# A change to a kernel

A Trainium2 kernel in raw Bass. Each change is traced through the code before it is run; then its result is given, and at the end why.

## The inputs

From the reference program:

~~~python
kernel_name = 'mk_sandwich_d2_jaxref_r8_7d4318'
~~~

The reference program's inputs, by name, type and shape:

~~~text
L0_attn_hidden_states: float32 [4, 256, 512]
L0_attn_W_in: float32 [2048, 512]
L0_attn_conv_w: float32 [1024, 4]
L0_attn_conv_b: float32 [1024]
L0_attn_W_x: float32 [64, 1024]
L0_attn_W_dt: float32 [1024, 32]
L0_attn_b_dt: float32 [1024]
L0_attn_A_log: float32 [1024, 16]
L0_attn_D: float32 [1024]
L0_attn_W_out: float32 [512, 1024]
L0_ffn_gate_w: int32 [1376, 512]
L0_ffn_gate_s: float32 [1376]
L0_ffn_up_w: int32 [1376, 512]
L0_ffn_up_s: float32 [1376]
L0_ffn_down_w: int32 [512, 1376]
L0_ffn_down_s: float32 [512]
L1_attn_Wq: float32 [4096, 512]
L1_attn_Wkr: float32 [512, 512]
L1_attn_Wdk: float32 [512, 512]
L1_attn_Wupk: float32 [512, 512]
L1_attn_Wupv: float32 [1024, 512]
L1_attn_Wo: float32 [512, 4096]
L1_ffn_w1: float32 [1792, 512]
L1_ffn_mean_w1: float32 [1792, 512]
L1_ffn_w2: float32 [512, 1792]
L1_ffn_mean_w2: float32 [512, 1792]
L1_ffn_w3: float32 [1792, 512]
L1_ffn_mean_w3: float32 [1792, 512]
~~~

## The kernel

This version passes the check below. Parts that the changes do not touch are left out, as marked.

~~~python
import numpy as np
import concourse.bass as bass
from concourse import mybir
F32 = mybir.dt.float32
F32R = mybir.dt.float32r
I32 = mybir.dt.int32
ALU = mybir.AluOpType
ACT = mybir.ActivationFunctionType
AX_X = mybir.AxisListType.X
P = 128
BATCH, SEQ, DM = 4, 256, 512
TOK = BATCH * SEQ
TT = TOK // P
KM = DM // P
HALF = 512
D_IN, N_ST, K_CONV, RANK = 1024, 16, 4, 32
KI = D_IN // P
NX = RANK + 2 * N_ST
# ... lines 19 to 21 left out
HEADS, GROUPS, HD = 32, 8, 128
HPG = HEADS // GROUPS
QT = SEQ // P
# ... lines 25 to 38 left out
KB = 1024
class Places:
    def __init__(self, nc, tag, start, end):
        self.nc, self.tag, self.at, self.end = nc, tag, start, end
    def __call__(self, name, shape, dt=F32):
# ... lines 44 to 48 left out
class Stretches:
    def __init__(self, nc, *stretches):
        self.places = [Places(nc, f"stretch{i}", a, b) for i, (a, b) in enumerate(stretches)]
    def __call__(self, name, shape, dt=F32):
        size = int(np.prod(shape[1:])) * 4
        for p in self.places:
            if p.at + size <= p.end:
                return p(name, shape, dt)
        raise ValueError(f"no room for {name}")
# ... lines 58 to 66 left out
def at_least(eng, sem, value):
    if isinstance(value, int) and value <= 0:
        return
    eng.wait_ge(sem, value)
# ... lines 71 to 82 left out
def f32(ap):
    return ap.bitcast(F32)
# ... lines 85 to 88 left out
def load_inputs(nc, M, x_in, consts):
    signals = Signals(nc)
    loaded = signals("inputs_loaded")
    made = signals("small_consts_made")
    with nc.Block() as block:
# ... lines 94 to 101 left out
        @block.gpsimd
        def _(pool):
            nc.gpsimd.memset(M.half[:, :], -0.5).then_inc(made, 1)
            nc.gpsimd.memset(M.ones[:, :], 1.0).then_inc(made, 1)
# ... lines 106 to 112 stand in the diff
    split_w, split_wl = sem("w_hi"), sem("w_lo")
    gated, h_hi, h_lo = sem("hidden_gated"), sem("hidden_hi"), sem("hidden_lo")
    h_first = sem("hidden_first")
    next_in, next_hi, next_lo = sem("next_weights_in"), sem("next_weights_hi"), sem("next_weights_lo")
    y_ready, scaled = sem("y_ready"), sem("y_scaled")
# ... lines 118 to 122 left out
    ahead_in, x_in = sem("ahead_in"), [sem(f"x_in{i}") for i in range(len(x_loads))]
    transposed, x_hi, x_lo, stored = sem("transposed"), sem("x_hi"), sem("x_lo"), sem("stored")
    if proj:
        if halves is None:
            wh, wl = [[place(f"{n}{k}", [P, DM], F32R)[:, :] for k in range(K)] for n in ("wh", "wl")]
        else:
# ... lines 129 to 134 stand in the diff
    xn = [place(f"xn{i}", [P, DM]) for i in range(2)]
    ident = M.const[:, C_ID:C_ID + P]
    ps_y = [M.ps[:, 2 * i + 1, :] for i in range(2)]
# ... lines 138 to 143 stand in the diff
        return ps_y[s]
    def x_of(t):
        return M.x[:, t, :]
    with nc.Block() as block:
        @block.sync
        def _(sp):
            for i, (_, dst, src) in enumerate(x_loads):
                sp.dma_start(dst, src).then_inc(x_in[i], 16)
            for i, (dst, src) in enumerate(ahead):
                sp.dma_start(dst, src).then_inc(next_in if i < len(next_split) else ahead_in, 16)
            for t in range(TT if store else 0):
                sp.wait_ge(x_new, t + 1)
                sp.dma_start(last_out[t * P:(t + 1) * P, :], M.x[:, t, :]).then_inc(stored, 16)
            if store:
                sp.wait_ge(stored, 16 * TT)
            if ahead:
                at_least(sp, next_in, 16 * len(next_split))
                sp.wait_ge(ahead_in, 16 * (len(ahead) - len(next_split)))
        @block.tensor
        def _(pe):
            def next_product(i):
                bank, split, hi, lo = next_products[i]
                pe.wait_ge(next_hi, split + 1)
                pe.wait_ge(next_lo, split + 1)
                at_least(pe, x_lo, TT // 2)
                for k in range(KM):
                    for j, (w, x) in enumerate(((hi, M.xh), (hi, M.xl), (lo, M.xh))):
                        nc.tensor.matmul(M.ps[:, bank, :], w(k), x[:, k, 0:HALF], start=(k == 0 and j == 0),
                                         stop=(k == KM - 1 and j == 2))
            def transposes(t, s):
                at_least(pe, xn_ready, t + 1)
                at_least(pe, x_lo, t - 1)
                for c in range(KM):
# ... lines 177 to 183 stand in the diff
                            pe.wait_ge(h_hi, 1)
                        nc.tensor.matmul(ps_y[s], hh[s][:, k, :], wh[k], start=(k == 0), stop=False)
                    for k in range(K):
                        nc.tensor.matmul(ps_y[s], hh[s][:, k, :], wl[k], start=False, stop=False)
                    pe.wait_ge(h_lo, 1)
                    for k in range(K):
# ... lines 190 to 205 stand in the diff
                if not store and t >= lag:
                    transposes(t - lag, (t - lag) % 2)
            for t in range(TT + (0 if store else lag)):
                step(t, t % 2)
            for i in range(2, len(next_products)):
                next_product(i)
# ... lines 212 to 218 stand in the diff
                    src = hg[s][:, :, :]
                nc.scalar.activation(hh[s][:, :, :], src, ACT.Copy).then_inc(h_hi, 1)
            def x_high(t, s):
                at_least(act, transposed, t + 1)
                nc.scalar.activation(M.xh[:, :, cols(t, P)], ps_t[s].rearrange("p (c q) -> p c q", c=KM), ACT.Copy).then_inc(x_hi, 1)
            def y_norm(t, s):
                act.wait_ge(y_shift, t + 1)
                nc.scalar.activation(ps_y[s], ps_y[s], ACT.Identity, scale=small[:, s, 9:10],
                                     bias=small[:, s, 10:11]).then_inc(y_normed, 1)
            def x_norm(t, s):
                act.wait_ge(x_shift, t + 1)
                at_least(act, transposed, t - 1)
# ... lines 231 to 237 stand in the diff
                if proj and not store and 0 <= t - 1 < TT:
                    x_norm(t - 1, 1 - s)
                if proj and t < TT:
                    y_norm(t, s)
                if 0 <= t - 2 < len(next_split):
# ... lines 243 to 249 stand in the diff
                hidden_hi(0, 0)
                for k in range(K):
                    nc.scalar.activation(wh[k], w_raw[:, k, :], ACT.Copy).then_inc(split_w, 1)
# ... lines 253 to 255 left out
        def _(pool):
            def gating(t, s):
                if gate is not None and t < TT:
                    at_least(pool, h_lo, t - 1)
                    nc.gpsimd.tensor_tensor(hg[s][:, :, :], hidden(t, s), gate(t, s),
# ... lines 261 to 268 stand in the diff
                nc.gpsimd.tensor_tensor(small[:, s, out:out + 1], small[:, s, col:col + 1], M.half[:, :],
                                        ALU.pow).then_inc(done, 1)
            to_new = 0 if proj or norm_only else 1
            def step(t, s):
                if not norm_only and t < TT:
                    rstd(y_var, y_rstd, 9, t, s, 8)
                if proj and t + 2 < TT:
                    hidden_low(t + 2, s)
                if not store and 0 <= t - to_new < TT:
# ... lines 278 to 284 stand in the diff
                    hidden_low(0, 0)
                else:
                    pool.wait_ge(h_lo, 1)
# ... lines 288 to 292 left out
        def _(dve):
            def x_norm(t, s):
                at_least(dve, x_rstd, t + 1)
                at_least(dve, transposed, t - 1)
                nc.vector.tensor_scalar(xn[s][:, :], x_of(t), small[:, s, 22:23], small[:, s, 25:26],
                                        ALU.subtract, ALU.mult).then_inc(xn_ready, 1)
            def x_low(t, s):
                dve.wait_ge(x_hi, t + 1)
                nc.vector.tensor_tensor(M.xl[:, :, cols(t, P)], ps_t[s].rearrange("p (c q) -> p c q", c=KM),
# ... lines 302 to 308 stand in the diff
                    at_least(dve, scaled, t + 1)
                nc.vector.bn_stats(small[:, s, 0:6], y).then_inc(y_stats, 1)
                at_least(dve, y_stats, t + 1)
# ... lines 312 to 324 left out
            def add_y(t, s):
                at_least(dve, y_normed, t + 1)
                nc.vector.tensor_tensor(x_of(t), ps_y[s], x_of(t), ALU.add).then_inc(x_new, 1)
            def residual(t, s):
                at_least(dve, y_rstd, t + 1)
                at_least(dve, x_new, t)
                nc.vector.tensor_scalar(tmp[:, :], y_of(t, s), small[:, s, 6:7], small[:, s, 9:10],
                                        ALU.subtract, ALU.mult).then_inc(y_normed, 1)
# ... lines 333 to 348 left out
            def step_proj(t):
# ... lines 350 to 360 left out
                if 0 <= t - 3 < len(next_split):
                    raw, hi, lo = next_split[t - 3]
                    dve.wait_ge(next_hi, t - 2)
                    nc.vector.tensor_tensor(lo, raw, f32(hi), ALU.subtract).then_inc(next_lo, 1)
            def step(t):
                if not norm_only and t < TT:
                    y_moments_of(t, t % 2)
                if not (store or norm_only) and 0 <= t - to_norm < TT:
                    x_norm(t - to_norm, (t - to_norm) % 2)
                if 0 <= t - to_new < TT:
                    if not norm_only:
                        residual(t - to_new, (t - to_new) % 2)
                    if not store:
                        x_moments_of(t - to_new, (t - to_new) % 2)
                if norm_only and 0 <= t - to_norm < TT:
# ... lines 376 to 382 stand in the diff
                for k in range(K):
                    dve.wait_ge(split_w, k + 1)
                    nc.vector.tensor_tensor(wl[k], w_raw[:, k, :], f32(wh[k]), ALU.subtract).then_inc(split_wl, 1)
            for t in range(TT + max(to_norm, to_low)):
                if proj:
# ... lines 388 to 391 left out
def widen_phase(nc, tag, M, place, F, kind, raw_dram, base_dram=None, hidden=None,
                x_conv=None, gate=None, scales=None, coeff=None, second=None, diff=None, raw=None, base=None, ahead=(), next_w=None, begun=None):
    signals = Signals(nc)
    sem = lambda n: signals(f"{tag}_{n}")
# ... lines 396 to 402 left out
    WC = 2 * KM * P
    RC = WC + DM if kind == "diff" else WC
    done = 0 if begun is None else 2
    if begun is None:
        wh = [place(f"wh{i}", [P, 2, KM, P], F32R) for i in range(2)]
        wl = [place(f"wl{i}", [P, 2, KM, P], F32R) for i in range(2)]
    else:
        wh, wl = begun
# ... lines 411 to 415 left out
        at, held = place.at, F * DM * 4
# ... lines 417 to 419 left out
        place.at = at + held
# ... lines 421 to 423 left out
        M.next_halves = [next_wh[:, k, :] for k in range(F)], [next_wl[:, k, :] for k in range(F)]
        M.next_range = at, at + held
# ... lines 426 to 430 left out
    ps = [[M.ps[:, 4 * s + 2 * a:4 * s + 2 * a + 2, :].rearrange("p a c -> p (a c)") for a in range(2)] for s in range(2)]
    with nc.Block() as block:
        @block.sync
        def _(sp):
# ... lines 435 to 450 left out
            for dst, src in ahead:
                sp.dma_start(dst, src).then_inc(ahead_in, 16)
            if ahead:
                sp.wait_ge(ahead_in, 16 * len(ahead))
# ... lines 455 to 475 left out
        def _(act):
            def prepare(f, s):
                if kind == "diff":
# ... lines 479 to 481 left out
                    src = full[s][:, 0:WC]
                else:
                    at_least(act, raw_in[s], (f - s) * 8)
                    src = raw[s][:, 0:WC]
# ... lines 486 to 497 left out
            def step(f, s):
# ... lines 499 to 504 left out
                if kind == "ssm":
                    at_least(act, prod, 2 * f + 1)
                    at_least(act, first_done, f - 1)
                    nc.scalar.activation(mid[s][:, :], ps[s][0], ACT.Identity, bias=M.vec[:, bass.ds(f + V_CB, 1)],
                                         scale=M.vec[:, bass.ds(f * K_CONV + V_CW + K_CONV - 1, 1)]).then_inc(tap, 1)
# ... lines 510 to 515 left out
                else:
# ... lines 517 to 520 left out
                    nc.scalar.activation(m[:, :], ps[s][0], ACT.Silu, scale=sc).then_inc(first_done, 1)
# ... lines 522 to 532 left out
        def _(pool):
            def lows(f, s):
# ... lines 535 to 537 left out
                src = full[s][:, 0:WC] if kind == "diff" else raw[s][:, 0:WC]
                nc.gpsimd.tensor_tensor(flat(wl[s]), src, f32(flat(wh[s])), ALU.subtract).then_inc(w_lo, 1)
            def difference(f, s):
                at_least(pool, raw_in[s], (f - s) * 16)
                at_least(pool, w_lo, f - 1)
                nc.gpsimd.tensor_tensor(full[s][:, :], raw[s][:, :], base[s][:, :], ALU.subtract).then_inc(w_diff, 1)
            def step(f, s):
# ... lines 545 to 548 left out
                if diff is not None and exists(f, N_SUMS):
                    at_least(pool, d_in[s], (f - s) * 48 + 96)
                    for a in range(3):
                        nc.gpsimd.tensor_tensor(dw[s][:, a, :], dw[s][:, a, :], dm[s][:, a, :], ALU.subtract).then_inc(d_sub, 1)
# ... lines 553 to 558 left out
        def _(dve):
            def int_lows(f, s):
                at_least(dve, w_hi, f + 1 - done)
                nc.vector.tensor_tensor(flat(wl[s]), raw[s][:, :], f32(flat(wh[s])), ALU.subtract).then_inc(w_lo, 1)
            def next_lows(f):
                for k in rows_at[f]:
                    dve.wait_ge(next_hi, k + 1)
                    nc.vector.tensor_tensor(next_wl[:, k, :], next_raw[:, k, :], f32(next_wh[:, k, :]), ALU.subtract).then_inc(next_lo, 1)
            def whole(f, s):
                at_least(dve, w_sign, f + 1)
                for a, lo, hi in ((0, 0, WC // 2), (1, WC // 2, WC), (2, WC, RC)):
                    src = full[s][:, lo:hi]
# ... lines 571 to 573 left out
            def step(f, s):
# ... lines 575 to 580 left out
                if kind == "ssm":
                    m = mid[s][:, :].rearrange("p (b t) -> p b t", b=BATCH)
                    src = ps[s][0].rearrange("p (b t) -> p b t", b=BATCH)
# ... lines 584 to 588 left out
                else:
# ... lines 590 to 592 left out
                    nc.vector.scalar_tensor_tensor(hidden[:, bass.ds(f, 1), :].rearrange("p a c -> p (a c)"), ps[s][1],
# ... lines 594 to 596 left out
                    if done and diff is not None and isinstance(f, int) and f >= 7:
# ... lines 598 to 601 left out
                int_lows(0, 0)
            paired_steps(dve, F, step, tail=tail)
            if kind != "ssm":
                dve.wait_ge(second_done, F)
# ... lines 606 to 612 stand in the diff
    NT = NC * PAIRS
    OWN_AT = (1, 4)
    BANK, DECAY = (0, 1, 2, 3, 0, 4, 2, 3, 1, 4, 0, 3, 2, 4), (0, 1, 2, 0, 1, 2, 0, 1, 2, 3, 0, 1, 2, 3)
    CW = NC * SEQ
# ... lines 617 to 622 stand in the diff
    inflow_pool, inflow_pe, decayed, scanned = sem("inflow_pool"), sem("inflow_pe"), sem("decayed"), sem("scanned")
    decayed_first, y_copied, y_back = sem("decayed_first"), sem("y_copied"), sem("y_back")
    weighted, weighted_pool = sem("weighted"), sem("weighted_pool")
    summed, summed_pool, finished, skip_ready = sem("summed"), sem("summed_pool"), sem("finished"), sem("skip_ready")
    gated = sem("gated")
# ... lines 628 to 648 left out
    halves = [slice(h * HALF, (h + 1) * HALF) for h in range(2)]
# ... lines 650 to 659 left out
    ps_y = M.ps[:, 7, 0:SEQ]
# ... lines 661 to 674 left out
    def scans_by(s, p):
        return s * (PAIRS + 1) + p + 2
# ... lines 677 to 686 left out
    with nc.Block() as block:
        @block.sync
        def _(sp):
            def rows(b, dst, n, k):
                return dst, bc_dram[b:b + 1, n:n + k, :].broadcast_to((P, k, SEQ))
            def load(b):
                sp.wait_ge(inflow_pool, b * KI)
                sp.dma_start(*rows(b, bm[:, :, :], 0, NC)).then_inc(b_in, 16)
                for h in range(SLOTS):
                    sp.wait_ge(weighted_pool, b * KI * SLOTS - 2 + h)
                    sp.dma_start(*rows(b, cm[:, 4 * h:4 * h + 4, :], N_ST + 4 * h, 4)).then_inc(c_in[h], 16)
                    if h < OWN:
                        sp.wait_ge(weighted, b * KI * OWN - 1 + h)
                        n = 4 * SLOTS + NC * h
                        sp.dma_start(*rows(b, cm[:, n:n + NC, :], N_ST + n, NC)).then_inc(c_own_in[h], 16)
            sp.wait_ge(normed, 2)
            for b in range(BATCH):
                sp.dma_start(bc_dram[b, :, :], ssm[RANK:NX, b * SEQ:(b + 1) * SEQ]).then_inc(stored, 16)
            sp.wait_ge(stored, 16 * BATCH)
            sp.dma_start(bm[:, :, :], bc_dram[0:1, 0:NC, :].broadcast_to((P, NC, SEQ))).then_inc(bm_in, 16)
# ... lines 707 to 715 stand in the diff
            def drive(s, r):
                at_least(pool, u_flipped, s - 1)
                nc.gpsimd.tensor_tensor(u[r], flat_dt[:, cols(s, SEQ)], flat_x[:, cols(s, SEQ)], ALU.mult).then_inc(u_ready, 1)
            def inflow(s, r, b):
                at_least(pool, b_in, b * 16)
                at_least(pool, summed_pool, (s - 2) * SLOTS + 1)
                pool.wait_ge(u_ready, s + 1)
                nc.gpsimd.tensor_tensor(by_state(half_slot(r, 0)), bm[:, :, :],
                                        u[r].rearrange("p (a t) -> p a t", a=1).broadcast_to((P, NC, SEQ)),
                                        ALU.mult).then_inc(inflow_pool, 1)
            def gating(s):
                pool.wait_ge(finished, s + 1)
                nc.gpsimd.tensor_tensor(flat_x[:, cols(s, SEQ)], flat_x[:, cols(s, SEQ)], flat_gate[:, cols(s, SEQ)],
                                        ALU.mult).then_inc(gated, 1)
            def weigh(s, r, h, b):
# ... lines 731 to 734 left out
                pool.wait_ge(scanned, scans_by(s, (0, 3, 6)[h]))
                nc.gpsimd.tensor_tensor(slot[h][r], slot[h][r], weights(4 * h, 4), ALU.mult).then_inc(weighted_pool, 1)
# ... lines 737 to 766 left out
            pool.wait_ge(gated, TILES)
        @block.scalar
        def _(act):
            def keep(s):
                act.wait_ge(summed_pool, (s + 1) * SLOTS)
                at_least(act, y_back, s)
                nc.scalar.activation(y_kept, ps_y, ACT.Copy).then_inc(y_copied, 1)
            def finish(s):
                act.wait_ge(y_back, s + 1)
                nc.scalar.activation(flat_x[:, cols(s, SEQ)], ps_back, ACT.Copy).then_inc(finished, 1)
            def turn(s, r):
                act.wait_ge(u_flipped, s + 1)
                nc.scalar.activation(ut[r], ps_u, ACT.Copy).then_inc(u_turned, 1)
            def skip(s, r):
                nc.scalar.activation(xd[r], flat_x[:, cols(s, SEQ)], ACT.Identity,
                                     scale=M.vec[:, bass.ds(s + V_D, 1)]).then_inc(skip_ready, 1)
            def decays(s, bank, first, signal):
                for n in range(NC):
                    ins = nc.scalar.activation(by_state(bank)[:, n, 1:SEQ], flat_dt[:, bass.ds(s * SEQ + 1, SEQ - 1)], ACT.Exp,
                                               scale=M.vec[:, bass.ds(s * N_ST + V_AL + first + n, 1)])
                ins.then_inc(signal, 1)
            def decay_start(s):
                at_least(act, scanned, scans_by(s - 1, -1))
                decays(s, decay_first, 0, decayed_first)
            def decay_pair(s, r, p):
                at_least(act, scanned, scans_by(*last_use(DECAY, s, r, p)))
                decays(s, decay_of(r, p), STATES_OF[p], decayed)
            def diagonals(b, p):
                if not isinstance(p, int) or p < PAIRS:
                    at_least(act, inflow_pe, (b - 1) * KI * PAIRS)
                    for t in range(QT):
                        for n in range(NC):
# ... lines 799 to 804 stand in the diff
                    first = isinstance(s, int) and s == 0
                    last = final(b, r, switch)
                    decay_pair(s, r, 3)
# ... lines 808 to 815 left out
                        finish(s - 1)
                    if not last:
                        decay_start(s + 1)
# ... lines 819 to 824 stand in the diff
            def magnitude(i):
                h, f = i // KI, i % KI
                act.wait_ge(pre, i + 1)
# ... lines 828 to 836 left out
            def root(h):
                act.wait_ge(eps_added, h + 1)
                nc.scalar.activation(sq[:, halves[h]], sq[:, halves[h]], ACT.Sqrt).then_inc(rooted, 1)
            nc.scalar.activation(M.vec[:, V_AL:V_D], M.vec[:, V_AL:V_D], ACT.Exp).then_inc(a_exp, 1)
            for h in range(2):
                act.wait_ge(raw_ready, h + 1)
                nc.scalar.activation(sq[:, halves[h]], ps_x[:, halves[h]], ACT.Square).then_inc(squared, 1)
                nc.scalar.activation(raw[:, halves[h]], ps_x[:, halves[h]], ACT.Copy).then_inc(kept, 1)
# ... lines 845 to 851 left out
            for i in range(KI, PIECES):
                if i == KI + 2:
                    act.wait_ge(b_flipped, 1)
                    nc.scalar.activation(b_turned[:, :].rearrange("p (i n) -> p i n", n=NT), ps_b[:, :, B_OWN:B_OWN + NT],
                                         ACT.Copy).then_inc(b_kept, 1)
# ... lines 857 to 861 left out
            for i, f in enumerate(LOG_ORDER):
# ... lines 863 to 868 left out
            turn(0, 0)
            act.wait_ge(dt_done, KI)
            decay_start(0)
# ... lines 872 to 877 stand in the diff
        def _(dve):
            def recur_first(s, r):
                dve.wait_ge(inflow_pool, s + 1)
                dve.wait_ge(decayed_first, s + 1)
                nc.vector.tensor_tensor_scan(half_slot(r, 0), decay_first, half_slot(r, 0), 0.0, ALU.mult, ALU.add).then_inc(scanned, 1)
            def recur(s, r, p):
                dve.wait_ge(inflow_pe, s * PAIRS + p + 1)
                dve.wait_ge(decayed, s * PAIRS + p + 1)
                out = state_of(r, p)
                if p in slot_of:
                    h = slot_of[p] // 2
                    at_least(dve, summed_pool, (s - (2 if h == 0 else 1)) * SLOTS + h + 1)
                    out = half_slot(r, slot_of[p])
                nc.vector.tensor_tensor_scan(out, decay_of(r, p), state_of(r, p), 0.0, ALU.mult, ALU.add).then_inc(scanned, 1)
# ... lines 892 to 894 left out
            def weigh(s, r, i):
                dve.wait_ge(scanned, scans_by(s, OWN_AT[i]))
                nc.vector.tensor_tensor(own[i], state_of(r, OWN_AT[i]), weights(4 * SLOTS + NC * i, NC), ALU.mult).then_inc(weighted, 1)
# ... lines 898 to 920 left out
            def mean_eps(h):
                dve.wait_ge(mean_ready, h + 1)
                nc.vector.tensor_scalar(sq[:, halves[h]], ps_m[:, halves[h]], RMS_EPS, None, ALU.add).then_inc(eps_added, 1)
            def normalise(h):
                dve.wait_ge(rooted, h + 1)
                nc.vector.reciprocal(sq[:, halves[h]], sq[:, halves[h]]).then_inc(inverse, 1)
                dve.wait_ge(inverse, h + 1)
                dve.wait_ge(kept, h + 1)
                nc.vector.tensor_tensor(ssm[0:NX, halves[h]], raw[:, halves[h]], sq[:, halves[h]], ALU.mult).then_inc(normed, 1)
# ... lines 930 to 940 left out
            for i, f in enumerate(LOG_ORDER):
# ... lines 942 to 944 left out
            dve.wait_ge(dt_done, KI)
            dve.wait_ge(cm_in, 16)
            for d in [decay_first] + decay:
# ... lines 948 to 953 stand in the diff
                pe.wait_ge(u_ready, s + 1)
                at_least(pe, u_turned, s)
                at_least(pe, finished, s - 2)
                for t in range(QT):
                    mm = nc.tensor.transpose(ps_u[:, t * P:(t + 1) * P], u[r][:, t * P:(t + 1) * P], ident)
                mm.then_inc(u_flipped, 1)
            def inflow(s, r, p, b):
                if p == 0:
                    at_least(pe, diag_made, b * PAIRS)
# ... lines 963 to 981 left out
            def slot_sums(s, r, h):
                pe.wait_ge(weighted_pool, s * SLOTS + h + 1)
# ... lines 984 to 991 left out
            def back(s):
                pe.wait_ge(y_copied, s + 1)
                at_least(pe, finished, s)
                pe.wait_ge(u_turned, min(s + 3, TILES) if isinstance(s, int) else s + 3)
# ... lines 996 to 1025 left out
            def mean(h):
                pe.wait_ge(squared, h + 1)
                nc.tensor.matmul(ps_m[:, halves[h]], block_mean[:, :], sq[:, halves[h]], start=True, stop=True).then_inc(mean_ready, 1)
# ... lines 1029 to 1037 left out
            for i in range(PIECES):
# ... lines 1039 to 1049 left out
                nc.tensor.matmul(ps_dt[i % 4], wdt[:, f * P:(f + 1) * P], ssm[:, halves[h]], start=True, stop=True).then_inc(pre, 1)
            pe.wait_ge(b_kept, 1)
            flip(0, 0)
            pe.wait_ge(diag_first, QT)
            inflow(0, 0, 0, 0)
# ... lines 1055 to 1064 stand in the diff
    sem = lambda n: signals(f"kv_{n}")
    R = ROPE_HALF
    NF, VC = 3 * KM, GROUPS * HD
    BUFS = 4
# ... lines 1069 to 1072 left out
    RING = 3
# ... lines 1074 to 1081 left out
    split = len(items) - RING
# ... lines 1083 to 1085 left out
    ps = [M.ps[:, 2 * s:2 * s + 2, :].rearrange("p a c -> p (a c)") for s in range(BUFS)]
# ... lines 1087 to 1092 left out
    with nc.Block() as block:
        @block.sync
        def _(sp):
            for it, (kind, i) in enumerate(items):
# ... lines 1097 to 1099 left out
                src, dst = (w_kv[:, i * KM * P:(i + 1) * KM * P], raw[it % RING][:, 0:KM * P]) if kind == "step" else (w_v[:, i, :], raw[it % RING][:, :])
                sp.dma_start(dst, src).then_inc(raw_in[it % RING], 16)
            sp.wait_ge(w_lo, split)
# ... lines 1103 to 1106 left out
        def _(pe):
# ... lines 1108 to 1123 left out
            nc.tensor.matmul(M.ps[:, 7, 0:3], M.ones[:, :], M.row_sums[:, :], start=True, stop=True).then_inc(total, 1)
# ... lines 1125 to 1139 left out
            pe.wait_ge(w_lo, split)
# ... lines 1141 to 1151 left out
        def _(act):
            def high(it):
# ... lines 1154 to 1157 left out
                src, hi, _ = weight(it)
                nc.scalar.activation(hi, src, ACT.Copy).then_inc(w_hi, 1)
            def evacuate(f):
                act.wait_ge(prod, f + 1)
                src = ps[f % BUFS]
                if f >= NF:
                    if f == NF + TT // 2:
                        act.wait_ge(rotated, 4 * KM)
                    nc.scalar.activation(V[:, f - NF, :], src, ACT.Copy).then_inc(v_kept, 1)
                elif kinds[f] == "latent":
                    nc.scalar.activation(ch[:, f, :], src, ACT.Copy).then_inc(c_hi, 1)
# ... lines 1169 to 1188 left out
        def _(pool):
            def low(it):
                pool.wait_ge(w_hi, it - RING + 1)
                src, hi, lo = weight(it)
# ... lines 1193 to 1207 left out
        def _(dve):
# ... lines 1209 to 1218 left out
            for f in range(NF):
                src = ps[f % BUFS]
# ... lines 1221 to 1236 left out
def attention_mlp_phase(nc, M, place, raw, wqh, wql, K, V, acc, wq, wo, w_mlp, b_mlp, hidden, down, mid,
                        mw_raw, mw_base, mwh, mwl, xn, down_halves):
    signals = Signals(nc)
    sem = lambda n: signals(f"att_{n}")
# ... lines 1241 to 1258 left out
    prod, gated, kept = sem("mlp_products"), sem("mlp_gated"), sem("mlp_hidden_kept")
# ... lines 1260 to 1262 left out
    WC = 2 * KM * P
# ... lines 1264 to 1306 left out
    with nc.Block() as block:
# ... lines 1308 to 1482 left out
        def _(act):
# ... lines 1484 to 1547 left out
            def gate(f):
# ... lines 1549 to 1875 left out
def program(nc, D, out, stop_after=None, taps=None):
    M = type("Memory", (), {})()
    M.ps = nc.alloc_psum_tensor("psum", [P, 8, HALF], F32)
    base = (nc.sbuf_base + 31) // 32 * 32
    end = nc.sbuf_usable_end // 32 * 32
    resident = Places(nc, "res", base, base + 6 * KB)
    M.const = resident("const", [P, C_END])
    M.ones = resident("ones", [P, P])
    M.half = resident("half", [P, 1])
    M.diff_sums = resident("diff_sums", [P, 3, N_SUMS])
    M.row_sums = resident("row_sums", [P, 3])
    M.coeff = resident("coeff", [P, 3])
    z = resident.at
    at = lambda tag, kb: Places(nc, tag, z + kb * KB, end)
    M.x = at("tok", 0)("x", [P, TT, DM])
    opnd = at("opnd", 16)
    M.xh, M.xl = opnd("xh", [P, KM, TOK], F32R), opnd("xl", [P, KM, TOK], F32R)
    M.scratch32 = at("scratch", 16)("s", [P, 8 * TOK])
    mamba = at("ssm", 48)
    x_conv = mamba("x_conv", [P, BATCH, KI * SEQ])
    gate = mamba("gate", [P, BATCH, KI * SEQ])
    dt = mamba("dt", [P, BATCH, KI * SEQ])
    M.vec = mamba("vec", [P, V_END])
    free = (mamba.at - z + KB - 1) // KB
    par = at("par", free)
    wx, wdt, block_mean = par("wx", [P, KI, NX]), par("wdt", [P, D_IN]), par("block_mean", [NX, NX])
    ssm_in = at("in", free + 8)
    in_raw = [ssm_in(f"raw{i}", [P, 2 * KM * P]) for i in range(2)]
    w_res = at("w_out", 116)("w", [P, KI, DM])
    scan_places = at("scan", free + 19)
    bm, cm = scan_places("bm", [P, 2, SEQ]), scan_places("cm", [P, N_ST, SEQ])
    b_turned = scan_places("b_turned", [P, TT * (N_ST - 2)])
    diag = scan_places("diag", [P, QT, N_ST - 2, P]), at("diag_odd", free)("diag", [P, QT, N_ST - 2, P])
    more_decay = [at("decays", free + 15 + 2 * i)(f"decay{i}", [P, HALF]) for i in range(2)]
    top = 190
    gu = at("gu", top)
# ... lines 1912 to 1917 left out
    RC = (2 * KM * P + DM)
    def step_weights(buffers, dram, width):
        return [(b[:, 0:width], dram[:, i * width:(i + 1) * width]) for i, b in enumerate(buffers)]
    load_inputs(nc, M, D["x"], D["const"])
    if stop_after == "load": return M
    tokens = D["x"].rearrange("(t p) c -> p t c", p=P)
    finish_phase(nc, "n0", M, at("n0", free), 0, norm_only=True,
                 x_loads=[(t, M.x[:, t:u, :], tokens[:, t:u, :]) for t, u in ((1, 2), (2, 4), (4, TT))],
                 ahead=step_weights(in_raw, D["w_in"], 2 * KM * P) + [(M.vec[:, :], D["vec"]), (M.const[:, P:], D["const"][:, P:])])
    if stop_after == "n0": return M
    widen_phase(nc, "in", M, ssm_in, KI, "ssm", D["w_in"], x_conv=x_conv, gate=gate, raw=in_raw,
# ... lines 1929 to 1935 stand in the diff
    hidden = mlp("hidden", [P, F0, TOK])
    down_at = mlp.at
    down = mlp("down", [P, F0, DM], I32)
    down_low = Places(nc, "down_low", down_at, mlp.at)("wl", [P, F0, DM], F32R)
    scale_row = mlp("down_s", [P, DM])
    mlp0 = mlp.at
# ... lines 1942 to 1949 stand in the diff
                 ahead=step_weights(gu_raw, D["w_gu"], 2 * KM * P) + [(sc[0][:, :], D["gate_s"]), (sc[1][:, :], D["up_s"]),
                                                                        (down[:, :, :], D["w_down"]),
                                                                        (scale_row[:, :], D["down_s"].broadcast_to((P, DM)))])
    if stop_after == "fa": return M
    widen_phase(nc, "mi", M, Places(nc, "mi", mlp0, z + (top - 16) * KB), F0, "int", D["w_gu"], hidden=hidden, scales=sc, raw=gu_raw,
                next_w=(down, down_low), begun=(mi_wh, mi_wl),
                diff=dict(pairs=[(D["dw1"], D["dm1"]), (D["dw3"], D["dm3"]), (D["dw2"], D["dm2"])], sums=M.diff_sums))
# ... lines 1957 to 1959 left out
    kv_wh, kv_wl = [[kv_w(f"{n}{i}", [P, KM * P], F32R) for i in range(3)] for n in ("wh", "wl")]
    block = lambda w: (lambda k: w[:, k * P:(k + 1) * P])
    finish_phase(nc, "fb", M, Stretches(nc, (mlp0, halves_from), (halves_to, z + 176 * KB)), F0, hidden=plain(hidden),
                 halves=M.next_halves, out_scale=scale_row,
                 next_split=[(kv_raw[i][:, 0:KM * P], kv_wh[i][:, :], kv_wl[i][:, :]) for i in range(3)],
                 next_products=[(2 * i, i, block(kv_wh[i]), block(kv_wl[i])) for i in range(3)],
                 ahead=step_weights(kv_raw, D["w_kv"], KM * P))
# ... lines 1967 to 1969 left out
    K, V = att("k", [P, GROUPS, TOK]), att("v", [P, TT, GROUPS * HD])
    M.K, M.V, M.ch = K, V, ch
# ... lines 1972 to 1975 left out
    place = Stretches(nc, (z + 64 * KB, z + 80 * KB), (z + 144 * KB, z + 176 * KB), (query.at, end))
# ... lines 1977 to 2048 left out
def kernel(**inputs):
# ... lines 2050 to 2053 left out
    D = {n: nc.dram_tensor(f"in_{n}", v.shape, mybir.dt.from_np(v.dtype), kind="ExternalInput").ap() for n, v in arrays.items()}
    D["bc"] = nc.dram_tensor("bc_rows", (BATCH, 2 * N_ST, SEQ), F32).ap()
# ... lines 2056 to 2059 left out
~~~

## The check

Each version is built for the chip and then run in the instruction-level simulator with its race detector on. The run must end, and the outputs must be finite and agree with the reference within bounds. A version can fail by a data race, a semaphore race, a deadlock, NaN or inf, wrong values, a read of memory that it has not written, or a refusal by the build. The simulator fills memory that was never written with NaN and refuses most reads of bytes that still belong to an earlier tile.

## Change 1, to the kernel above

~~~diff
--- before.py
+++ after.py
@@ -106,7 +106,7 @@
             pool.wait_ge(made, 2)
     signals.close()
 def finish_phase(nc, tag, M, place, K, hidden=None, gate=None, w_raw=None, acc=None,
-                 out_scale=None, last_out=None, norm_only=False, ahead=(), x_loads=(), halves=None, next_split=(), next_products=()):
+                 out_scale=None, last_out=None, norm_only=False, ahead=(), x_loads=(), halves=None, begun=None, next_split=(), next_products=()):
     signals = Signals(nc)
     sem = lambda n: signals(f"{tag}_{n}")
     proj = hidden is not None
@@ -129,6 +129,8 @@
             wh, wl = halves
         hh = [place(f"hh{i}", [P, K, P], F32R) for i in range(2)]
         hl = [place(f"hl{i}", [P, K, P], F32R) for i in range(2)]
+        hh_of = lambda t: hh[t % 2] if begun is None or t != 1 else begun[0]
+        hl_of = lambda t: hl[t % 2] if begun is None or t != 1 else begun[1]
         hg = [place(f"hg{i}", [P, K, P]) for i in range(2)] if gate is not None else None
     small = place("small", [P, 2, 32])
     tmp = place("tmp", [P, DM])
@@ -138,6 +140,7 @@
     ps_t = [M.ps[:, 2 * i + 5, :] for i in range(2)]
     store = last_out is not None
     lag = 1 if norm_only else 2
+    made, split = (0, 0) if begun is None else (1, 2)
     def y_of(t, s):
         if not proj:
             return acc[:, bass.ds(t, 1), :].rearrange("p a c -> p (a c)")
@@ -177,7 +180,9 @@
                     mm = nc.tensor.transpose(ps_t[s][:, c * P:(c + 1) * P], xn[s][:, c * P:(c + 1) * P], ident)
                 mm.then_inc(transposed, 1)
             def step(t, s):
-                if proj and t == 0 and halves is not None:
+                if t < made:
+                    pass
+                elif proj and t == 0 and halves is not None:
                     pe.wait_ge(h_first, 1)
                     for k in range(K):
                         if k == K // 2:
@@ -190,16 +195,16 @@
                         mm = nc.tensor.matmul(ps_y[s], hl[s][:, k, :], wh[k], start=False, stop=(k == K - 1))
                     mm.then_inc(y_ready, 1)
                 elif proj and t < TT:
-                    at_least(pe, h_hi, t + 1)
-                    at_least(pe, h_lo, t + 1)
+                    at_least(pe, h_hi, t + 1 - split)
+                    at_least(pe, h_lo, t + 1 - split)
                     at_least(pe, x_new, t - 1)
                     for k in range(K):
-                        if isinstance(t, int) and t == 0:
+                        if t == 0:
                             pe.wait_ge(split_w, k + 1)
                             pe.wait_ge(split_wl, k + 1)
-                        nc.tensor.matmul(ps_y[s], hh[s][:, k, :], wh[k], start=(k == 0), stop=False)
-                        nc.tensor.matmul(ps_y[s], hh[s][:, k, :], wl[k], start=False, stop=False)
-                        mm = nc.tensor.matmul(ps_y[s], hl[s][:, k, :], wh[k], start=False, stop=(k == K - 1))
+                        nc.tensor.matmul(ps_y[s], hh_of(t)[:, k, :], wh[k], start=(k == 0), stop=False)
+                        nc.tensor.matmul(ps_y[s], hh_of(t)[:, k, :], wl[k], start=False, stop=False)
+                        mm = nc.tensor.matmul(ps_y[s], hl_of(t)[:, k, :], wh[k], start=False, stop=(k == K - 1))
                     mm.then_inc(y_ready, 1)
                 if next_products and TT <= t < TT + 2:
                     next_product(t - TT)
@@ -212,7 +217,7 @@
         @block.scalar
         def _(act):
             def hidden_hi(t, s):
-                at_least(act, y_ready, t - 1)
+                at_least(act, y_ready, t - 1 - made)
                 src = hidden(t, s)
                 if gate is not None:
                     at_least(act, gated, t + 1)
@@ -231,7 +236,7 @@
                 nc.scalar.activation(xn[s][:, :], x_of(t), ACT.Identity, scale=small[:, s, 25:26],
                                      bias=small[:, s, 26:27]).then_inc(xn_ready, 1)
             def step(t, s):
-                if proj and t + 1 < TT:
+                if proj and (split + 1 if split else 0) <= t + 1 < TT:
                     hidden_hi(t + 1, 1 - s)
                 if not store and t > lag:
                     x_high(t - lag - 1, (t - lag - 1) % 2)
@@ -243,7 +248,9 @@
                     raw, hi, _ = next_split[t - 2]
                     act.wait_ge(next_in, 16 * len(next_split))
                     nc.scalar.activation(hi, raw, ACT.Copy).then_inc(next_hi, 1)
-            if proj and halves is not None:
+            if split:
+                hidden_hi(2, 0)
+            elif proj and halves is not None:
                 nc.scalar.activation(hh[0][:, 0:K // 2, :], hidden(0, 0)[:, 0:K // 2, :], ACT.Copy).then_inc(h_first, 1)
                 nc.scalar.activation(hh[0][:, K // 2:K, :], hidden(0, 0)[:, K // 2:K, :], ACT.Copy).then_inc(h_hi, 1)
             elif proj:
@@ -261,8 +268,8 @@
                                             ALU.mult).then_inc(gated, 1)
             def hidden_low(t, s):
                 src = hidden(t, s) if gate is None else hg[s][:, :, :]
-                at_least(pool, y_ready, t - 1)
-                at_least(pool, h_hi, t + 1)
+                at_least(pool, y_ready, t - 1 - made)
+                at_least(pool, h_hi, t + 1 - split)
                 nc.gpsimd.tensor_tensor(hl[s][:, :, :], src, f32(hh[s][:, :, :]), ALU.subtract).then_inc(h_lo, 1)
             def rstd(var, done, out, t, s, col):
                 at_least(pool, var, t + 1)
@@ -278,7 +285,7 @@
                     rstd(x_var, x_rstd, 25, t - to_new, (t - to_new) % 2, 24)
                 if proj:
                     gating(t + 3, 1 - s)
-            if proj:
+            if proj and not split:
                 gating(0, 0)
                 gating(1, 1)
                 if halves is None:
@@ -302,7 +309,7 @@
                                         f32(M.xh[:, :, cols(t, P)]), ALU.subtract).then_inc(x_lo, 1)
             def y_moments_of(t, s):
                 if proj:
-                    at_least(dve, y_ready, t + 1)
+                    at_least(dve, y_ready, t + 1 - made)
                 y = y_of(t, s)
                 if out_scale is not None:
                     nc.vector.tensor_tensor(y, ps_y[s], out_scale[:, :], ALU.mult).then_inc(scaled, 1)
@@ -376,7 +383,9 @@
                     x_norm(t - to_norm, (t - to_norm) % 2)
                 if not store and 0 <= t - to_low < TT:
                     x_low(t - to_low, (t - to_low) % 2)
-            if proj and halves is not None:
+            if split:
+                pass
+            elif proj and halves is not None:
                 dve.wait_ge(h_hi, 1)
                 nc.vector.tensor_tensor(hl[0][:, :, :], hidden(0, 0), f32(hh[0][:, :, :]), ALU.subtract).then_inc(h_lo, 1)
             elif proj:
@@ -606,7 +615,7 @@
             if diff is not None:
                 dve.wait_ge(next_lo, F)
     signals.close()
-def scan_phase(nc, M, place, par, x_conv, gate, dt, bc_dram, bm, cm, b_turned, diag, more_decay, w_next, w_next_dram, wx, wdt, block_mean):
+def scan_phase(nc, M, place, par, x_conv, gate, dt, bc_dram, bm, cm, b_turned, diag, more_decay, w_next, w_next_dram, out_high, out_wl, out_hidden, wx, wdt, block_mean):
     signals = Signals(nc)
     sem = lambda n: signals(f"scan_{n}")
     NC, PAIRS, SLOTS, OWN = 2, 7, 3, 2
@@ -617,6 +626,13 @@
     HW = 2 * CW
     TILES = BATCH * KI
     w_in = sem("next_weight_in")
+    out_hi, out_lo, token_hi, token_lo = sem("out_weight_hi"), sem("out_weight_lo"), sem("token_hi"), sem("token_lo")
+    out_multiplied = sem("out_multiplied")
+    EARLY_OUT = KI - 2
+    out_early, out_late = out_high
+    out_wh = [out_early[:, k, :] for k in range(EARLY_OUT)] + [out_late[:, k, :] for k in range(KI - EARLY_OUT)]
+    token_tile = lambda t: x_conv[:, t // QT, :].rearrange("p (d c) -> p d c", d=KI)[:, :, (t % QT) * P:(t % QT + 1) * P]
+    ps_out = M.ps[:, 1, :]
     b_in, c_in = sem("b_in"), [sem(f"c_in{h}") for h in range(SLOTS)]
     c_own_in = [sem(f"c_own_in{i}") for i in range(OWN)]
     heads_zero, u_ready, u_flipped, u_turned = sem("heads_zero"), sem("u_ready"), sem("u_flipped"), sem("u_turned")
@@ -707,9 +723,10 @@
             sp.dma_start(cm[:, :, :], bc_dram[0:1, N_ST:2 * N_ST, :].broadcast_to((P, N_ST, SEQ))).then_inc(cm_in, 16)
             for b in range(1, BATCH):
                 load(b)
-            sp.wait_ge(scanned, (BATCH - 1) * KI * (PAIRS + 1))
-            sp.wait_ge(u_ready, (BATCH - 1) * KI + 1)
-            sp.dma_start(w_next[:, :, :], w_next_dram).then_inc(w_in, 16)
+                if b == BATCH - 2:
+                    sp.wait_ge(scanned, (b * KI + KI // 2) * (PAIRS + 1))
+                    sp.wait_ge(u_ready, b * KI + KI // 2 + 1)
+                    sp.dma_start(w_next[:, :, :], w_next_dram).then_inc(w_in, 16)
             sp.wait_ge(w_in, 16)
         @block.gpsimd
         def _(pool):
@@ -799,6 +816,13 @@
                             ins = nc.scalar.activation(diag[b % 2][:, t, bass.ds(p * NC + n, 1), :].rearrange("p a q -> p (a q)"), ident,
                                                        ACT.Identity, scale=b_turned[:, bass.ds((b * QT + t) * NT + p * NC + n, 1)])
                     ins.then_inc(diag_made, 1)
+            def out_weight(j, r):
+                act.wait_ge(w_in, 16)
+                if isinstance(j, int):
+                    src, out = w_next[:, j * 2 + r, :], out_late[:, r, :]
+                else:
+                    src, out = [w[:, bass.ds(j * 2 + r, 1), :].rearrange("p a c -> p (a c)") for w in (w_next, out_early)]
+                nc.scalar.activation(out, src, ACT.Copy).then_inc(out_hi, 1)
             def body(b, j, switch):
                 for r in range(2):
                     s = b * KI + j * 2 + r
@@ -819,6 +843,8 @@
                         skip(s + 1, 1 - r)
                     if b < BATCH - 1:
                         diagonals(b + 1, j * 2 + r)
+                    else:
+                        out_weight(j, r)
                     if not last:
                         for p in range(3):
                             decay_pair(s + 1, 1 - r, p)
@@ -872,6 +898,8 @@
             for p in range(3):
                 decay_pair(0, 0, p)
             pairs(act, body)
+            act.wait_ge(gated, KI)
+            nc.scalar.activation(out_hidden[0][:, :, :], token_tile(1), ACT.Copy).then_inc(token_hi, 1)
             keep(TILES - 1)
             finish(TILES - 1)
         @block.vector
@@ -948,6 +976,15 @@
                 nc.vector.memset(by_state(d)[:, :, 0:1], 0.0).then_inc(heads_zero, 1)
             dve.wait_ge(heads_zero, 5)
             pairs(dve, body)
+            dve.wait_ge(weighted_pool, TILES * SLOTS)
+            for k in range(KI):
+                dve.wait_ge(out_hi, k + 1)
+                dve.wait_ge(out_multiplied, k + 1)
+                nc.vector.tensor_tensor(out_wl[k], w_next[:, k, :], f32(out_wh[k]), ALU.subtract).then_inc(out_lo, 1)
+            dve.wait_ge(token_hi, 1)
+            nc.vector.tensor_tensor(out_hidden[1][:, :, :], token_tile(1), f32(out_hidden[0][:, :, :]), ALU.subtract).then_inc(token_lo, 1)
+            dve.wait_ge(token_lo, 1)
+            dve.wait_ge(out_lo, KI)
         @block.tensor
         def _(pe):
             def flip(s, r):
@@ -1055,10 +1092,20 @@
             inflow(0, 0, 1, 0)
             pe.wait_ge(dt_done, KI)
             inflow(0, 0, 2, 0)
+            def first_product(k):
+                nc.tensor.matmul(ps_out, token_tile(0)[:, k, :], w_next[:, k, :], start=(k == 0), stop=(k == KI - 1)).then_inc(out_multiplied, 1)
             pairs(pe, body)
             own_sums(TILES - 1, 1)
+            pe.wait_ge(scanned, scans_by(TILES - 1, -1))
+            pe.wait_ge(gated, KI)
+            pe.wait_ge(w_in, 16)
+            for k in range(3):
+                first_product(k)
             slot_sums(TILES - 1, 1, 2)
+            first_product(3)
             back(TILES - 1)
+            for k in range(4, KI):
+                first_product(k)
     signals.close()
 def key_value_phase(nc, M, place, spare, raw, wh, wl, K, V, ch, cl, w_kv, w_v, wq_raw, wqh, wql, wq):
     signals = Signals(nc)
@@ -1929,7 +1976,12 @@
                 ahead=[(wx[:, :, :], D["w_x"]), (wdt[:, :], D["w_dt"]), (block_mean[:, :], D["block_mean"])])
     M.x_conv, M.gate, M.dt = x_conv, gate, dt
     if stop_after == "in": return M
-    scan_phase(nc, M, scan_places, par, x_conv, gate, dt, D["bc"], bm, cm, b_turned, diag, more_decay, w_res, D["w_out"], wx, wdt, block_mean)
+    out_high = at("out_high", 80)("wh", [P, KI - 2, DM], F32R), at("out_high_end", 132)("wh", [P, 2, DM], F32R)
+    out_low = at("out_low", 116)("wl", [P, KI, DM], F32R)
+    out_halves = [w[:, k, :] for w in out_high for k in range(w.shape[1])], [out_low[:, k, :] for k in range(KI)]
+    out_hidden = [at("out_tokens", kb)(n, [P, KI, P], F32R) for n, kb in (("hh", 185), ("hl", 16))]
+    scan_phase(nc, M, scan_places, par, x_conv, gate, dt, D["bc"], bm, cm, b_turned, diag, more_decay, w_res, D["w_out"],
+               out_high, out_halves[1], out_hidden, wx, wdt, block_mean)
     if stop_after == "scan": return M
     tile_of = lambda a: (lambda t, s: a[:, t // QT, :].rearrange("p (d c) -> p d c", d=KI)[:, :, s * P:(s + 1) * P])
     mlp = at("mlp0", 48)
@@ -1942,8 +1994,8 @@
     wide = at("mi_w", top - 16)
     mi_wh, mi_wl = [[wide(f"{n}{i}", [P, 2, KM, P], F32R) for i in range(2)] for n in ("wh", "wl")]
     part = lambda w, a: (lambda k: w[:, a, k, :])
-    finish_phase(nc, "fa", M, Stretches(nc, (z + 80 * KB, down_at), (z + 132 * KB, z + (top - 16) * KB), (gu.at, end)), KI,
-                 hidden=tile_of(x_conv), w_raw=w_res,
+    finish_phase(nc, "fa", M, Stretches(nc, (z + 136 * KB, z + (top - 16) * KB)), KI,
+                 hidden=tile_of(x_conv), halves=out_halves, begun=out_hidden,
                  next_split=[(gu_raw[i][:, 0:2 * KM * P],) + tuple(w[i][:, :, :, :].rearrange("p a k o -> p (a k o)") for w in (mi_wh, mi_wl))
                              for i in range(2)],
                  next_products=[(4 * i + 2 * a, i, part(mi_wh[i], a), part(mi_wl[i], a)) for i in range(2) for a in range(2)],
~~~

### Trace

1. Hunks in order.
 - `finish_phase` gains `begun`. `hh_of`/`hl_of` give tile 1 from `begun`, and `made, split = 1, 2`.
 - PE `step` skips t=0 and shifts the `h_hi`/`h_lo` waits by 2.
 - Act `hidden_hi`, pool `hidden_low` and DVE `y_moments_of` shift their `y_ready` waits by 1. The prologues for tiles 0 and 1 go away.
 - `scan_phase` gains five semaphores, `out_wh`, `token_tile` and `ps_out` (bank 1).
 - The SP load of `w_next` moves into b=2.
 - Act adds `out_weight` and a token copy. DVE adds the low halves. PE adds `first_product`.
 - `program` places `out_high` at 80 and 132, `out_low` at 116, and `out_hidden` at 185 and 16. "fa" gets one stretch, 136 to 174 KB.

2. Byte map, in KB past z. `x_conv`, `gate` and `dt` are 4·2048·4 = 32 KB each: 48–80, 80–112, 112–144. One tile s is 1 KB, so `dt` tile s sits at 112+s. `w_res` is 8·512·4 = 16 KB at 116–132, which is `dt` tiles 4..19.

3. Does the earlier DMA of `w_next` overwrite `dt` still in use? At b=2 the waits are `scanned` ≥ (16+4)·8 = 160 and `u_ready` ≥ 21. By `scans_by`, tile 19's last scan is 19·8+6+2 = 160. Its decays were therefore produced, and act's reads of `flat_dt` for tiles 0..19 are done. `drive` 0..20 is done too. Tile 19 ends at 132, exactly the end of `w_res`, so the move is ordered. `load(3)` follows it on SP, and tiles up to 23 need only `load(2)`, so 160 is reached without it.

4. `out_weight` in b=3 first waits `w_in` 16. For non-int j it writes `out_early`, 6·2 KB = 80–92, over `gate` tiles 0..11. For int j it writes `out_late`, 132–136, over `dt` tiles 20..23. The test `not isinstance(p, int) or p < PAIRS` in `diagonals` shows that j=3 is the integer trip, giving k=6,7, and that symbolic trips stay below it. Could `gating` of tiles 0..11 still be reading? By s=24 act has passed `keep` of a tile past 20, through `summed_pool`, PE and `weighted_pool`, which pool signals long after those gatings. `drive(23)` is behind `u_ready`, `u_flipped` and `u_turned` by s=30. Both writes are clear. The body of `pairs` is left out.

5. `first_product` reads `token_tile(0)`, eight [128,128] blocks of batch 0, and `w_next`. Both operands are F32, a legal pair, and the output is 512 columns in one bank. Its waits are `gated` ≥ 8 (all of batch 0, tiles 0..7) and `w_in` 16. The start flag is set only at k=0 and stop only at k=7.

6. Is bank 1 free then? The values of `BANK` index `state`; bank 1 itself is `decay_first`. DVE `recur_first` reads it. `own_sums(TILES - 1, 1)` comes before the products on PE; its body is left out, but it consumes the weighted `own` buffers, whose weighing follows the last tile's `recur_first` on DVE. The added `scanned` wait is 31·8+1 = 249, which is that `recur_first`, weaker than that but enough for bank 1. The remaining scan, p=6, uses bank 6, and `ps_y` is bank 7. A start flag clears only its own bank, as the Trainium skill's PSUM page says, so interleaving `slot_sums` into bank 7 does not disturb the group.

7. `out_wl[k]` has the same bytes as `w_next[:, k, :]`. Can the subtraction destroy a row too early? DVE waits `out_hi` ≥ k+1 (act has read row k) and `out_multiplied` ≥ k+1 (PE has read row k). `out_hi` rises in the order 0..7 on act. Source and destination coincide exactly, not shifted, so no row is read after it changes.

8. Does the tail hang? PE: `own_sums`, products 0..2, `slot_sums`, product 3, `back`, products 4..7. `back` needs `y_copied`, from `keep(31)`, which needs `summed_pool` 96 from `slot_sums`, already issued. Act's token copy before `keep` waits only `gated` 8. DVE waits on PE, and PE needs nothing from DVE's new tail. No cycle.

9. `out_hidden[0]` (8·128·4 = 4 KB) is 185–189. `scan_places` starts at free+19; with `vec` under 1 KB that is 164, `bm` ends at 166, `cm` at 182, then `b_turned`, and `diag[0]` is 182.4–196.4. `diag[0]` serves even batches, last b=2. Act writes after all its b=3 trips, behind scans of b=3. `V_END` is left out; up to free=147 the address stays clear of `cm` and `b_turned`.

10. `out_hidden[1]` is 16–20, inside `scratch32`. Could PE still read slots there? DVE reaches this write after `out_multiplied` ≥ 8, and product 7 is PE's last instruction, after `slot_sums` and `back`. The pool weighings are done by `weighted_pool` 96. That ordering covers any slot layout there.

11. In "fa" the same 16–20 is `M.xh`. `x_high(0)` waits `transposed` 1, and PE issues `transposes(0)` in step 2, after tile 1's products. The TensorE page says matmuls start and end in program order, so the overwrite comes later. At 185–189 lie `mi_wl` 0 and 1 (182–190), written by DVE at t=3 and 4, after DVE's `y_moments_of(1)` needed `y_ready` 1, tile 1's product. Clear as well.

12. Counts in "fa". PE t=1 waits nothing and reads `begun`. At t=2 it waits `h_hi` 1 and `h_lo` 1, from `hidden_hi(2, 0)` and pool step 0's `hidden_low(2, 0)`. At t=7 both are 6. Act starts at `hidden_hi(3)` in its step 2, so every tile 2..7 is made once. `hidden_hi(4)` waits `y_ready` 2, tiles 1 and 2, so `hh[0]` is free. `y_moments_of(0)` reads bank 1 with no wait, filled before the phase; the next PE write there, t=2, waits `x_new` 1. `h_lo` now rises only from pool.

13. Is pool held? `hidden_low(3)` in its step 1 needs act step 2, which needs `x_rstd(0)` (pool step 0) and `y_rstd(1)` (just before). It advances.

14. Space in "fa": hh 8, hl 8, small 0.25, tmp 2, xn 4, about 22 of 38 KB. The old stretch (80, `down_at`) together with `out_early` ending at 92 fits `down` starting there, so the `ahead` DMAs miss the halves; the value of `F0` is left out.

15. Nothing found stands. The riskiest new access is DVE's overwrite of `w_next` through `out_wl`, closed by `dve.wait_ge(out_multiplied, k + 1)`. Next is bank 1, closed by `own_sums` ahead of it. The forecast is that the version passes, with the left-out PSUM map as the residual risk.

Verdict before the run: it passes the check (chance of passing: 82 in 100).

### Result

The version passed the check. It also gave the right result on a Trainium2 chip.

## Why change 1 passed

A near version failed with a data race:

~~~text
RaceCondition: Single-core race (core 0)
READ(scan_cm_70) without proper synchronization with prior op WRITE(out_tokens_hh_993) which is Activation instruction #814, but this READ is only synchronized with Activation instructions through #809.
Prior Instruction I-3938 : ACT Activation wait:S[scan_gated]>=8 out=[dt.float32r@out_tokens_hh_993_set:[[1024, 128], [1, 1024]]] in=[dt.float32@ssm_x_conv_59_set+128:[[8192, 128], [256, 8], [1, 128]], 0, 1, 0] func=ActivationFunctionType.Copy  update:S[scan_token_hi]++1
[cut]
~~~

From that version to this one:

~~~diff
--- before.py
+++ after.py
@@ -1980,5 +1980,5 @@
     out_low = at("out_low", 116)("wl", [P, KI, DM], F32R)
     out_halves = [w[:, k, :] for w in out_high for k in range(w.shape[1])], [out_low[:, k, :] for k in range(KI)]
-    out_hidden = [at("out_tokens", 182 + 4 * i)(n, [P, KI, P], F32R) for i, n in enumerate(("hh", "hl"))]
+    out_hidden = [at("out_tokens", kb)(n, [P, KI, P], F32R) for n, kb in (("hh", 185), ("hl", 16))]
     scan_phase(nc, M, scan_places, par, x_conv, gate, dt, D["bc"], bm, cm, b_turned, diag, more_decay, w_res, D["w_out"],
                out_high, out_halves[1], out_hidden, wx, wdt, block_mean)
~~~

The easiest place to break is the address of `out_hidden[0]`, the float32r copy of token tile 1. Act writes it after its own b=3 trips and `act.wait_ge(gated, KI)`, and the message shows that these do not order it against the last reads of `cm`.

The printed code fixes the layout closely. `M.vec[:, bass.ds(s * N_ST + V_AL + first + n, 1)]` with s up to 31 needs 512 columns, and `V_D` is indexed by the same s, so `vec` takes more than 2 KiB. `free` is then at least 147. At 147, `bm` is 166–168, `cm` 168–184 and `b_turned` ends near 184.4.

The near version put `hh` at 182–186, over states 14 and 15 of `cm`. These are the operand `weights(4 * SLOTS + NC * i, NC)` for i = 1, so the unordered reader is likely DVE's `weigh` late in the scan; the message names `scan_cm_70` but its reader is cut.

The line `(("hh", 185), ("hl", 16))` moves the write above `cm` and `b_turned`. At 185–189 it overlaps the even-batch `diag`, last read by PE for b=2. Act gets there after waits on b=3's `scanned`, which follow `inflow_pe`. The deciding rule is the checker's, shown by the message: a read and a write of the same bytes need an ordering.

The trace in hindsight. The forecast was right. Step 9 decided it, and contains a false passage: "with `vec` under 1 KB that is 164, `bm` ends at 166, `cm` at 182", with `diag[0]` at "182.4–196.4". `vec` holds over 544 columns, more than 2 KiB, so `free` is at least 147; at 147 the scan area starts at 166, `cm` ends at 184, and `diag[0]` runs 184.4–198.4. Under the step's map the near version's 182 would have missed `cm`. Its remark that free=147 stays clear does hold, but `V_END` is left out, so the printed code gives 147 only as a lower bound; the pass supports the place. Step 15 ranks other accesses as riskier. Steps 4 and 6 lean on the left-out `pairs` and `own_sums`, and step 14 on the left-out value of `F0`; the pass supports them.

To carry over. When a change places a new buffer by a fixed address among live ones, bound each neighbour's size from the largest index used on it, then check that the write waits for the last reader of every byte it overlaps.
